# A change to a kernel

A Trainium2 kernel in raw Bass. Each change is traced through the code before it is run; then its result is given, and at the end why.

## The inputs

The reference program's inputs, by name, type and shape:

~~~text
x: float32 [32, 64, 256]
ctx_2048: float32 [32, 64, 256]
mask_BxS2_bf1: bool [32, 64]
L0_attn_wq: float32 [256, 256]
L0_attn_bq: float32 [256]
L0_attn_wk: float32 [256, 256]
L0_attn_bk: float32 [256]
L0_attn_wv: float32 [256, 256]
L0_attn_bv: float32 [256]
L0_attn_wo: float32 [256, 256]
L0_attn_bo: float32 [256]
L0_xattn_Wq: float32 [256, 256]
L0_xattn_Wk: float32 [256, 64]
L0_xattn_Wv: float32 [256, 64]
L0_xattn_Wo: float32 [256, 256]
L0_ffn_gate_w: float32 [8, 256]
L0_ffn_w_gate: float32 [8, 256, 176]
L0_ffn_w_up: float32 [8, 256, 176]
L0_ffn_w_down: float32 [8, 176, 256]
L0_ffn_shgate_w: float32 [256]
L0_ffn_shw_gate: float32 [256, 352]
L0_ffn_shw_up: float32 [256, 352]
L0_ffn_shw_down: float32 [352, 256]
~~~

## The kernel

This version passes the check below. Parts that the changes do not touch are left out, as marked.

~~~python
from contextlib import ExitStack
import numpy as np
import concourse.bass as bass
from concourse import mybir
F32 = mybir.dt.float32
U32 = mybir.dt.uint32
I32 = mybir.dt.int32
U8 = mybir.dt.uint8
BF16 = mybir.dt.bfloat16
F32R = mybir.dt.float32r
ALU = mybir.AluOpType
ACT = mybir.ActivationFunctionType
AX = mybir.AxisListType
P = 128
B, S, D = 32, 64, 256
TILES = B * S // P
KC = D // P
HEADS, DH = 16, 16
GROUPS = 4
SEQS = P // S
HALF = HEADS // 2
NE, H = 8, 176
HC = H // 2
# ... lines 24 to 31 stand in the diff
W_SHUP = W_SHGATE + KC * HS
W_SHDOWN = W_SHUP + KC * HS
W_END = W_SHDOWN + 3 * D
# ... lines 35 to 41 stand in the diff
LN_EPS = 1e-5
DEN_EPS = 1e-8
BIG = float(np.finfo(np.float32).max)
def wait(eng, sem, count):
    if isinstance(count, int) and count <= 0:
        return
    eng.wait_ge(sem, count)
def has(t, ahead):
    return not isinstance(t, int) or 0 <= t + ahead < TILES
def splits(t):
    return not isinstance(t, int) or 0 <= t - FIRST_SPLIT < W_PARTS
def attention_iterations(eng, body, last, before_0, before_1):
# ... lines 54 to 59 left out
    with eng.Fori(0, len(STEADY) // 2) as pair:
# ... lines 61 to 65 left out
def spread(ap, axis, n):
    shape = list(ap.shape)
    shape[axis] = n
    return ap.broadcast_to(shape)
def build(nc, a, out):
    with ExitStack() as ctx:
        def sb(name, shape, dt=F32):
            return ctx.enter_context(nc.sbuf_tensor(name, shape, dt))
        def sem(name):
            return ctx.enter_context(nc.semaphore(name))
        ident = sb("ident", [P, P])
        neg_half = sb("neg_half", [P, 1])
        eps = sb("eps", [P, 1])
# ... lines 79 to 85 stand in the diff
        ones8 = sb("ones8", [P, NE])
# ... lines 87 to 93 stand in the diff
        st3 = sb("st3", [P, 6])
        mv3 = sb("mv3", [P, 2])
        neg_mean3 = sb("neg_mean3", [P, 1])
        ve3 = sb("ve3", [P, 1])
        rs3 = sb("rs3", [P, TILES])
        nb3 = sb("nb3", [P, TILES])
        xn3 = sb("xn3", [P, 2, D])
        lg = sb("lg", [P, TILES, NE + 1])
        nmx = sb("nmx", [P, TILES])
        lgs = sb("lgs", [P, TILES, NE])
        pe8 = sb("pe8", [P, TILES, NE])
        psum8 = sb("psum8", [P, TILES])
        prec8 = sb("prec8", [P, TILES])
        prob = sb("prob", [P, TILES, NE])
        prob2 = sb("prob2", [P, TILES, NE])
        is_top = sb("is_top", [P, TILES, NE])
# ... lines 110 to 113 left out
        w_choice = sb("w_choice", [P, 2, TILES])
        hot = sb("hot", [P, 2, TILES, NE])
        hot_b = sb("hot_b", [P, 2, TILES * NE], BF16)
        in_tile = sb("in_tile", [P, NE, TILES])
        upto = sb("upto", [P, NE, TILES])
        rowf = sb("rowf", [P, TILES, NE])
        row_x = sb("row_x", [P, 2, TILES, NE])
        posf = sb("posf", [P, 2, TILES])
        pos = sb("pos", [P, TILES, 2], U32)
        cnt_i = sb("cnt_i", [P, NE], I32)
        til_i = sb("til_i", [P, NE], I32)
        til = sb("til", [P, NE])
        cum = sb("cum", [P, NE])
        first = sb("first", [P, NE])
# ... lines 128 to 133 stand in the diff
            def sb_attn(name, shape, dt=F32):
                return attention.enter_context(nc.sbuf_tensor(name, shape, dt))
            wq = sb_attn("wq", [P, KC, D])
            wkv = sb_attn("wkv", [P, KC, 2 * D])
            wo = sb_attn("wo", [P, KC, D])
            bq1 = sb_attn("bq1", [P, KC])
# ... lines 140 to 150 left out
            mask_u8 = sb_attn("mask_u8", [P, TILES, S], U8)
# ... lines 152 to 181 left out
            w_route = sb_attn("w_route", [P, KC, ROUTE])
            xn3T = sb_attn("xn3T", [P, KC, P])
            alibi = sb_attn("alibi", [P, HEADS * S])
            key_off = sb_attn("key_off", [P, TILES, S])
            bias_t = sb_attn("bias_t", [P, HEADS * S])
            sc = sb_attn("sc", [P, HEADS * S])
# ... lines 188 to 194 stand in the diff
        s_gg = sb("s_gg", [P, HS])
# ... lines 196 to 202 stand in the diff
        e_h = sb("e_h", [P, 2, H])
# ... lines 204 to 214 stand in the diff
        EX, EG, EH, ED = 0, 2, 4, 6
        names = """x_first x_rest w_self w_cross const_in ident_in heads_in mask_in ctx_in w_out consts_v consts_p early_exp
            ln1_st ln1_mv ln1_ve ln1_rs ln1_done xn1T_mm xn1T_ready kv_mm q_mm k1_ready ke_ready kf_ready
            v_ready q1_ready qe_ready qf_ready kvs_mm kvs_ready numden_mm den_ready rden_ready o_ready oT_mm oT_ready
            attn_mm xbo_ready x1_ready
            ln2_st ln2_mv ln2_ve ln2_rs ln2_done xcT_mm xcT_ready ckv_mm q2_mm kbd_ready vbd_ready q2T_ready
            scores_mm bias_ready sc_ready smax_ready sub_ready exp_ready rsum_ready o2_ready o2T_mm
# ... lines 222 to 239 stand in the diff
        def alone(eng, passed):
            eng.sem_inc(passed, 1)
        block = ctx.enter_context(nc.Block())
        @block.sync
        def _(sp):
            sp.dma_start(x_all[:, 0:2, :], x_d[:, 0:2, :]).then_inc(sm["x_first"], 16)
# ... lines 246 to 252 left out
            sp.dma_start(x_all[:, 2:TILES, :], x_d[:, 2:TILES, :]).then_inc(sm["x_rest"], 16)
# ... lines 254 to 259 left out
            sp.dma_start(xwo[:, :, :], a["xwo"]).then_inc(sm["w_cross"], 16)
            sp.dma_start(row_head[:, :], a["row_head"]).then_inc(sm["mask_in"], 16)
            sp.dma_start(row_half[:, :], a["row_half"]).then_inc(sm["mask_in"], 16)
            sp.dma_start(alibi[:, :], a["alibi"]).then_inc(sm["mask_in"], 16)
            for s in range(SEQS):
                src = bass.AP(a["mask"].tensor, a["mask"].offset + s * S, [[0, S], [SEQS * S, TILES], [1, S]])
# ... lines 266 to 277 stand in the diff
            def next_weights(c, half):
                wait(sp, sm["w_lo_ready"], c - 1)
                sp.dma_start(w_stage[:, half, :], a["w_ffn"][:, bass.ds(c * W_PART, W_PART)]).then_inc(sm[f"w_part{half}"], 16)
            def zero_rows(part):
                sp.dma_start(xs_d[bass.ds(part * (ZERO_TILES * P), ZERO_TILES * P), :].rearrange("(n p) d -> p n d", p=P),
                             spread(zeros[:, :].rearrange("p (o d) -> p o d", o=1), 1, ZERO_TILES)).then_inc(sm["zeroed"], 16)
# ... lines 284 to 287 left out
            with sp.Fori(0, W_PARTS // 2 - 1) as pair:
# ... lines 289 to 291 left out
                next_ctx(c + 2)
                next_weights(c + 1, 1)
                zero_rows(pair)
            for t in range(W_PARTS + 1, TILES):
                next_ctx(t)
# ... lines 297 to 324 stand in the diff
            nc.gpsimd.memset(eps[:, :], LN_EPS).then_inc(sm["consts_p"], 1)
            pool.wait_ge(sm["consts_p"], 2)
            def rstd(mv, ve, rs, mv_sem, ve_sem, rs_sem, n):
                pool.wait_ge(mv_sem, n)
                nc.gpsimd.tensor_tensor(ve, mv, eps[:, :], ALU.add).then_inc(ve_sem, 1)
# ... lines 330 to 337 left out
            def rstd3(t):
                wait(pool, sm["ln3_rs"], t)
                rstd(mv3[:, 1:2], ve3[:, :], rs3[:, bass.ds(t, 1)], sm["ln3_mv"], sm["ln3_ve"], sm["ln3_rs"], t + 1)
                pool.wait_ge(sm["neg_mean_ready"], t + 1)
                pool.wait_ge(sm["ln3_rs"], t + 1)
                nc.gpsimd.tensor_tensor(nb3[:, bass.ds(t, 1)], neg_mean3[:, :], rs3[:, bass.ds(t, 1)], ALU.mult).then_inc(sm["ln3_nb"], 1)
            def add_bo(t):
                pool.wait_ge(sm["ln1_done"], t + 1)
                xt = x_all[:, bass.ds(t, 1), :].rearrange("p t d -> p (t d)")
                nc.gpsimd.tensor_tensor(xt, xt, bo[:, :], ALU.add).then_inc(sm["xbo_ready"], 1)
            def score_bias(t):
                wait(pool, sm["sc_ready"], t)
                ko = spread(key_off[:, bass.ds(t, 1), :], 1, HEADS)
                nc.gpsimd.tensor_tensor(bias_t[:, :].rearrange("p (h k) -> p h k", h=HEADS),
                                        alibi[:, :].rearrange("p (h k) -> p h k", h=HEADS), ko,
                                        ALU.add).then_inc(sm["bias_ready"], 1)
            def subtract_max(t):
                pool.wait_ge(sm["smax_ready"], t + 1)
                v = sc[:, :].rearrange("p (h k) -> p h k", h=HEADS)
                nc.gpsimd.tensor_tensor(v, v, spread(smax[:, :].rearrange("p (h o) -> p h o", o=1), 2, S),
                                        ALU.subtract).then_inc(sm["sub_ready"], 1)
            def split_low(c, half):
                pool.wait_ge(sm["w_hi_ready"], c + 1)
                cols = bass.ds(c * W_PART, W_PART)
# ... lines 362 to 378 left out
            nc.gpsimd.memset(zeros[:, :], 0.0).then_inc(sm["zeros_ready"], 1)
# ... lines 380 to 385 left out
            attention_iterations(pool, body, TILES + 3, before_0, before_1)
            pool.wait_ge(sm["const_in"], 16 * W_CONST)
            pool.wait_ge(sm["zeroed"], 16 * (W_PARTS // 2 - 1))
            pool.wait_ge(sm["xT_mm"], TILES)
            nc.gpsimd.tensor_copy(x_send[:, :, :, D:D + 1].rearrange("p t r o -> p t (r o)"), out_rows[:, :, :]
# ... lines 391 to 396 stand in the diff
                for r in range(2):
# ... lines 398 to 416 stand in the diff
            def transpose_x(t):
                pe.wait_ge(sm["ln1_done"], t + 1)
                for k in range(KC):
                    mm = T.transpose(ps[:, A0, k * P:(k + 1) * P], xn1[:, k * P:(k + 1) * P], ident[:, :])
                mm.then_inc(sm["xn1T_mm"], 1)
# ... lines 422 to 432 left out
            def key_value(t):
# ... lines 434 to 437 left out
                for s in range(SEQS):
                    rows = slice(s * S, (s + 1) * S)
# ... lines 440 to 445 left out
            def query_kv(t):
                pe.wait_ge(sm["kvs_ready"], t + 1)
                pe.wait_ge(sm["qf_ready"], t + 1)
                for c in range(2):
                    for s in range(SEQS):
                        mm = T.matmul(ps[s * S:(s + 1) * S, A1, c * (P + HALF):(c + 1) * (P + HALF)],
                                      qf[:, c, s * S:(s + 1) * S], kv_bd[:, s, c, :], start=True, stop=True)
# ... lines 453 to 472 left out
            def project_ctx(t):
# ... lines 474 to 480 left out
                for s in range(SEQS):
                    for r in range(2):
                        for k in range(KC):
                            mm = T.matmul(ps[r * S:(r + 1) * S, B2, 256 + s * S:256 + (s + 1) * S],
                                          xcT[:, KC + k, s * S:(s + 1) * S], xwv[:, k, :],
# ... lines 486 to 494 left out
            def scores(t, c):
# ... lines 496 to 502 left out
                for j in range(4):
                    q = slice(32 * j, 32 * j + 32)
                    for s in range(SEQS):
                        mm = T.matmul(ps[s * S:(s + 1) * S, B0 + j, c * P:(c + 1) * P],
                                      q2T[q, c, s * S:(s + 1) * S], k_bd[q, c, :, s * S:(s + 1) * S],
# ... lines 508 to 516 left out
            def probs_values(t, q):
# ... lines 518 to 520 left out
                for c in range(2):
                    for j in range(4):
                        for s in range(SEQS):
                            col = (c * 4 + j) * 2 * (DH + 1)
                            mm = T.matmul(ps[s * S:(s + 1) * S, A3, col:col + 2 * (DH + 1)],
                                          prT[:, 2 * j + c, s * S:(s + 1) * S],
# ... lines 527 to 553 left out
            def keep_warm(bank, n):
                for _ in range(n):
                    T.matmul(ps[:, bank, 0:D], zeros[:, 0:P], zeros[:, 0:D], start=True, stop=True)
# ... lines 557 to 606 left out
            def before_1():
                pe.wait_ge(sm["w_cross"], 16 * W_CROSS)
                pe.wait_ge(sm["const_in"], 16 * W_CONST)
# ... lines 610 to 619 left out
            pe.wait_ge(sm["w_lo_ready"], W_PARTS)
            pe.wait_ge(sm["x2_ready"], TILES)
            pe.wait_ge(sm["logits_ready"], TILES)
            def ranks():
                pe.wait_ge(sm["hotb_ready"], 1)
                for r in range(2):
                    T.matmul(ps[:, LG, 0:NE * TILES], before_b[:, :], hot_b[:, r, :], start=(r == 0), stop=(r == 1))
                for r in range(2):
                    mm = T.matmul(ps[:, LG, NE * TILES:2 * NE * TILES], ones_b[:, :], hot_b[:, r, :], start=(r == 0), stop=(r == 1))
                mm.then_inc(sm["rank_mm"], 1)
# ... lines 630 to 649 left out
            def shared_down(t, p):
                pe.wait_ge(sm["s_hl_ready"], t + 1)
                wait(pe, sm["x3_ready"], t)
# ... lines 653 to 671 left out
            with pe.Fori(1, TILES // 2 - 1) as pair:
# ... lines 673 to 677 left out
            def expert_of(i):
                return pe.value_load(slot_ei[0:1, i:i + 1], min_val=0, max_val=NE - 1)
            def transpose_slots(i, q):
# ... lines 681 to 683 left out
                for k in range(KC):
                    mm = T.transpose(ps[:, EX + p, k * P:(k + 1) * P], xs[:, q, k * P:(k + 1) * P], ident[:, :])
                mm.then_inc(sm["e_xT_mm"], 1)
            def gate_up(i, p, e):
                pe.wait_ge(sm["e_xl_ready"], i + 1)
                wait(pe, sm["e_h_ready"], i - 1)
                for k in range(KC):
                    mm = product(ps[:, EG + p, 0:2 * H], xh[:, p, k, :], xl[:, p, k, :], slice(0, P),
                                 bass.ds(e * (KC * 2 * H) + (W_GU + k * 2 * H), 2 * H), k == 0, k == KC - 1)
                mm.then_inc(sm["gu_mm"], 1)
            def transpose_h(i, p):
                pe.wait_ge(sm["e_h_ready"], i + 1)
                wait(pe, sm["e_hl_ready"], i - 1)
                for c in range(2):
                    mm = T.transpose(ps[0:HC, EH + p, c * P:(c + 1) * P], e_h[:, p, c * HC:(c + 1) * HC], ident[:, :])
                mm.then_inc(sm["e_hT_mm"], 1)
            def expert_down(i, p, e):
                pe.wait_ge(sm["e_hl_ready"], i + 1)
                wait(pe, sm["e_y_ready"], i - 1)
                for c in range(2):
                    mm = product(ps[:, ED + p, 0:D], e_hh[:, p, c, :], e_hl[:, p, c, :], slice(0, HC),
                                 bass.ds(e * (2 * D) + (W_DOWN + c * D), D), c == 0, c == 1)
                mm.then_inc(sm["e_down_mm"], 1)
            pe.wait_ge(sm["slots_ready"], 1)
# ... lines 708 to 713 left out
            for i in range(SLOT_TILES + 2):
                p = i % 2
                if i < SLOT_TILES:
# ... lines 717 to 720 left out
                if i == 2:
                    pe.wait_ge(sm["x3_ready"], TILES)
                if 1 <= i <= SLOT_TILES:
                    transpose_h(i - 1, 1 - p)
                if i + 2 < SLOT_TILES:
# ... lines 726 to 729 left out
        def _(act):
# ... lines 731 to 774 left out
            def split_high(c, half):
                act.wait_ge(sm[f"w_part{half}"], 8 * (c - half) + 16)
                A.activation(w_hi[:, bass.ds(c * W_PART, W_PART)], w_stage[:, half, :], ACT.Copy).then_inc(sm["w_hi_ready"], 1)
            def normalise3(t, out_ap):
                return A.activation(out_ap, x_all[:, bass.ds(t, 1), :].rearrange("p t d -> p (t d)"), ACT.Identity,
                                    bias=nb3[:, bass.ds(t, 1)], scale=rs3[:, bass.ds(t, 1)])
# ... lines 781 to 843 left out
            def send_rows(t):
                for r in range(2):
                    normalise3(t, x_send[:, bass.ds(t, 1), r, 0:D].rearrange("p t d -> p (t d)")).then_inc(sm["rows_ready"], 1)
# ... lines 847 to 876 left out
            A.activation(sgt[:, :], lg[:, :, NE:NE + 1].rearrange("p t o -> p (t o)"), ACT.Tanh, scale=0.5).then_inc(sm["sgt_ready"], 1)
            act.wait_ge(sm["lgs_ready"], 1)
            A.activation(pe8[:, :, :], lgs[:, :, :], ACT.Exp).then_inc(sm["pe8_ready"], 1)
# ... lines 880 to 883 left out
            with act.Fori(1, TILES // 2 - 2) as pair:
# ... lines 885 to 894 left out
            def expert_tanh(i, p):
                act.wait_ge(sm["gu_mm"], i + 1)
                wait(act, sm["e_gg_ready"], i - 1)
                A.activation(e_th[:, p, :], ps[:, EG + p, 0:H], ACT.Tanh, scale=0.5).then_inc(sm["e_th_ready"], 1)
            def h_high(i, p):
                act.wait_ge(sm["e_hT_mm"], i + 1)
                wait(act, sm["e_down_mm"], i - 1)
# ... lines 902 to 908 stand in the diff
                expert_tanh(i, p)
                if prev:
                    h_high(i - 1, 1 - p)
                if nxt2:
                    slots_high(i + 2, p)
                if prev2:
                    copy_y(i - 2, (q + 2) % 4)
            slots_high(0, 0)
            slots_high(1, 1)
# ... lines 918 to 939 stand in the diff
            def xt(t):
                return x_all[:, bass.ds(t, 1), :].rearrange("p t d -> p (t d)")
            V.memset(minus_one[:, :], -1.0).then_inc(sm["consts_v"], 1)
            V.memset(vo[:, :, 32:33], 1.0).then_inc(sm["consts_v"], 1)
            def ln1_stats(t):
# ... lines 945 to 947 left out
                V.bn_stats(st1[:, :], xt(t)).then_inc(sm["ln1_st"], 1)
# ... lines 949 to 951 left out
            def ln1_norm(t):
                v.wait_ge(sm["ln1_rs"], t + 1)
                wait(v, sm["xn1T_mm"], t)
                V.tensor_scalar(xn1[:, :], xt(t), mv1[:, 0:1], rs1[:, :], ALU.subtract, ALU.mult).then_inc(sm["ln1_done"], 1)
            def k_v_bias(t):
                v.wait_ge(sm["kv_mm"], t + 1)
                wait(v, sm["kf_ready"], t)
                V.tensor_tensor(k1[:, :], ps[:, A2, 0:D], bkv[:, 0:D], ALU.add).then_inc(sm["k1_ready"], 1)
                wait(v, sm["kvs_mm"], t)
                V.tensor_tensor(vo[:, :, 0:32], ps[:, A2, D:2 * D].rearrange("p (g e) -> p g e", e=32),
                                bkv[:, D:2 * D].rearrange("p (g e) -> p g e", e=32), ALU.add).then_inc(sm["v_ready"], 1)
# ... lines 963 to 973 left out
            def block_diagonal(t):
                v.wait_ge(sm["kvs_mm"], t + 1)
                wait(v, sm["numden_mm"], t)
                for s in range(SEQS):
                    g = ps[:, (A2, A1)[s], 0:66].rearrange("p (c o e) -> p c o e", o=1, e=33)
                    bm = spread(block_mask[:, :].rearrange("p (o j e) -> p o j e", o=1, e=32), 1, 2)
                    oh = spread(own_head[:, :].rearrange("p (o j) -> p o j", o=1), 1, 2)
                    V.tensor_tensor(kv_bd[:, s, :, 0:P].rearrange("p c (j e) -> p c j e", e=32),
                                    spread(g[:, :, :, 0:32], 2, 4), bm, ALU.mult)
                    last = V.tensor_tensor(kv_bd[:, s, :, P:P + HALF],
                                           spread(g[:, :, :, 32:33].rearrange("p c o e -> p c (o e)"), 2, HALF), oh, ALU.mult)
                last.then_inc(sm["kvs_ready"], 1)
            def divide(t):
                nd = ps[:, A1, 0:2 * (P + HALF)].rearrange("p (c n) -> p c n", c=2)
                v.wait_ge(sm["numden_mm"], t + 1)
                V.tensor_scalar(den[:, :, :], nd[:, :, P:P + HALF], DEN_EPS, None, ALU.add).then_inc(sm["den_ready"], 1)
# ... lines 990 to 993 left out
                V.tensor_tensor(o[:, :].rearrange("p (c h e) -> p c h e", c=2, e=DH),
                                nd[:, :, 0:P].rearrange("p c (h e) -> p c h e", e=DH),
                                spread(rden[:, :, :].rearrange("p c (h o) -> p c h o", o=1), 3, DH),
                                ALU.mult).then_inc(sm["o_ready"], 1)
            def residual1(t):
                v.wait_ge(sm["attn_mm"], t + 1)
                v.wait_ge(sm["xbo_ready"], t + 1)
                V.tensor_tensor(xt(t), ps[:, A1, 0:D], xt(t), ALU.add).then_inc(sm["x1_ready"], 1)
            def ln2_stats(t):
# ... lines 1003 to 1006 left out
                V.bn_stats(st2[:, :], xt(t)).then_inc(sm["ln2_st"], 1)
# ... lines 1008 to 1010 left out
            def ln2_norm(t):
                v.wait_ge(sm["ln2_rs"], t + 1)
                wait(v, sm["xcT_mm"], t)
                V.tensor_scalar(xn2[:, :], xt(t), mv2[:, 0:1], rs2[:, :], ALU.subtract, ALU.mult).then_inc(sm["ln2_done"], 1)
            def score_add(t):
# ... lines 1016 to 1018 left out
                V.tensor_tensor(sc[:, :].rearrange("p (j c) -> p j c", j=4), ps[:, B0:B3 + 1, 0:256],
                                bias_t[:, :].rearrange("p (j c) -> p j c", j=4), ALU.add).then_inc(sm["sc_ready"], 1)
# ... lines 1021 to 1025 left out
            def scale_values(t):
# ... lines 1027 to 1031 left out
                V.tensor_tensor(o2[:, :].rearrange("p (h e) -> p h e", e=DH), nd[:, :, 0:DH],
                                spread(rsum[:, :].rearrange("p (h o) -> p h o", o=1), 2, DH), ALU.mult).then_inc(sm["o2_ready"], 1)
            def residual2(t):
                v.wait_ge(sm["xo_mm"], t + 1)
                V.tensor_tensor(xt(t), ps[:, A3, 0:D], xt(t), ALU.add).then_inc(sm["x2_ready"], 1)
            def ln3_stats(t):
                v.wait_ge(sm["x2_ready"], t + 1)
                alone(v, sm["dve_passed"])
                V.bn_stats(st3[:, :], xt(t)).then_inc(sm["ln3_st"], 1)
# ... lines 1041 to 1045 left out
            def negate_mean3(t):
                v.wait_ge(sm["ln3_mv"], t + 1)
                wait(v, sm["ln3_nb"], t)
                V.tensor_scalar(neg_mean3[:, :], mv3[:, 0:1], -1.0, None, ALU.mult).then_inc(sm["neg_mean_ready"], 1)
            def keep_logits(t):
                v.wait_ge(sm["route_mm"], t + 1)
                V.tensor_copy(lg[:, bass.ds(t, 1), :].rearrange("p t e -> p (t e)"), ps[:, B2, 0:ROUTE]
                              ).then_inc(sm["logits_ready"], 1)
            def cross_constants():
                v.wait_ge(sm["w_cross"], 16 * W_CROSS)
                v.wait_ge(sm["mask_in"], 16 * W_MASK)
                V.tensor_copy(xwk_rep[:, :, :, :, :].rearrange("p k g h d -> p (k g) h d"),
                              spread(xwk[:, :, :].rearrange("p k (g o d) -> p (k g) o d", g=GROUPS, o=1), 2, HEADS // GROUPS)
                              ).then_inc(sm["consts_v"], 1)
                for h in range(2):
                    V.tensor_copy(v_bd[:, :, :, h, DH:DH + 1].rearrange("p q g o -> p (q g) o"),
                                  spread(row_half[:, h:h + 1].rearrange("p (g o) -> p g o", o=1), 1, 2 * SEQS * GROUPS)
                                  ).then_inc(sm["consts_v"], 1)
                V.tensor_scalar(key_off[:, :, :], mask_u8[:, :, :], -1.0, BIG, ALU.add, ALU.mult).then_inc(sm["consts_v"], 1)
# ... lines 1065 to 1103 left out
            V.tensor_scalar(bkv[:, 0:D], bkv[:, 0:D], 1.0, None, ALU.add).then_inc(sm["consts_v"], 1)
            V.tensor_scalar(bq1[:, :], bq1[:, :], 1.0, None, ALU.add).then_inc(sm["consts_v"], 1)
# ... lines 1106 to 1112 left out
            v.wait_ge(sm["const_in"], 16 * W_CONST)
            V.tensor_copy(before_b[:, :], before[:, :]).then_inc(sm["consts_v"], 1)
# ... lines 1115 to 1123 left out
            def chained(ins):
                step[0] += 1
                ins.then_inc(sm["routing"], 1)
                v.wait_ge(sm["routing"], step[0])
            def by_expert(ap):
                return spread(ap.rearrange("p (t o) -> p t o", o=1), 2, NE)
            def by_tile(ap):
                return spread(ap.rearrange("p (o e) -> p o e", o=1), 1, TILES)
            def shared_h(t, p):
                v.wait_ge(sm["s_th_ready"], t + 1)
                V.scalar_tensor_tensor(out=s_gg[:, :], in0=s_th[:, :], scalar=1.0, in1=ps[:, GT + p, 0:HS],
                                       op0=ALU.add, op1=ALU.mult).then_inc(sm["s_gg_ready"], 1)
# ... lines 1136 to 1138 left out
                V.scalar_tensor_tensor(out=s_h[:, p, :], in0=s_gg[:, :], scalar=sg4[:, bass.ds(t, 1)], in1=ps[:, UP + p, 0:HS],
                                       op0=ALU.mult, op1=ALU.mult).then_inc(sm["s_h_ready"], 1)
# ... lines 1141 to 1146 left out
            def residual3(t):
                v.wait_ge(sm["s_down_mm"], t + 1)
                V.tensor_tensor(xt(t), ps[:, DN, 0:D], xt(t), ALU.add).then_inc(sm["x3_ready"], 1)
# ... lines 1150 to 1160 left out
            chained(V.tensor_reduce(nmx[:, :], lg[:, :, 0:NE], AX.X, ALU.max))
            V.tensor_tensor(lgs[:, :, :], lg[:, :, 0:NE], by_expert(nmx[:, :]), ALU.subtract).then_inc(sm["lgs_ready"], 1)
            v.wait_ge(sm["sgt_ready"], 1)
            V.tensor_scalar(sg4[:, :], sgt[:, :], 1.0, 0.25, ALU.add, ALU.mult).then_inc(sm["sg4_ready"], 1)
            v.wait_ge(sm["pe8_ready"], 1)
            chained(V.tensor_reduce(psum8[:, :], pe8[:, :, :], AX.X, ALU.add))
            chained(V.reciprocal(prec8[:, :], psum8[:, :]))
            chained(V.tensor_tensor(prob[:, :, :], pe8[:, :, :], by_expert(prec8[:, :]), ALU.mult))
            for r, pr_r in enumerate((prob, prob2)):
                chained(V.tensor_reduce(top[:, r, :], pr_r[:, :, :], AX.X, ALU.max))
                chained(V.tensor_tensor(is_top[:, :, :], pr_r[:, :, :], by_expert(top[:, r, :]), ALU.is_equal))
                chained(V.tensor_tensor(is_top[:, :, :], is_top[:, :, :], by_tile(rev8[:, :]), ALU.mult))
                chained(V.tensor_reduce(top_e[:, :], is_top[:, :, :], AX.X, ALU.max))
                chained(V.tensor_tensor(hot[:, r, :, :], by_expert(top_e[:, :]), by_tile(rev8[:, :]), ALU.is_equal))
                if r == 0:
                    v.wait_ge(sm["sg4_ready"], 1)
                    shared(0, 0, False, False, True)
                    chained(V.scalar_tensor_tensor(out=prob2[:, :, :], in0=hot[:, 0, :, :], scalar=-2.0, in1=prob[:, :, :],
                                                   op0=ALU.mult, op1=ALU.add))
            V.tensor_copy(hot_b[:, :, :], hot[:, :, :, :].rearrange("p r t e -> p r (t e)")).then_inc(sm["hotb_ready"], 1)
            chained(V.tensor_tensor(tsum[:, :], top[:, 0, :], top[:, 1, :], ALU.add))
# ... lines 1182 to 1187 stand in the diff
            chained(V.tensor_tensor_scan(upto[:, :, :].rearrange("p e t -> p (e t)"), not_first[:, :, :].rearrange("p e t -> p (e t)"),
                                         in_tile[:, :, :].rearrange("p e t -> p (e t)"), 0.0, ALU.mult, ALU.add))
            chained(V.tensor_scalar(cnt_i[:, :], upto[:, :, TILES - 1:TILES].rearrange("p e o -> p (e o)"), float(P - 1), None, ALU.add))
            chained(V.tensor_scalar(til_i[:, :], cnt_i[:, :], 7, None, ALU.logical_shift_right))
            chained(V.tensor_copy(til[:, :], til_i[:, :]))
            chained(V.tensor_tensor_scan(cum[:, :], ones8[:, :], til[:, :], 0.0, ALU.mult, ALU.add))
            chained(V.tensor_tensor(first[:, :], cum[:, :], til[:, :], ALU.subtract))
            chained(V.tensor_tensor(upto[:, :, :], upto[:, :, :], in_tile[:, :, :], ALU.subtract))
            chained(V.scalar_tensor_tensor(out=rowf[:, :, :], in0=by_tile(first[:, :]), scalar=float(P),
                                           in1=upto[:, :, :].rearrange("p e t -> p t e"), op0=ALU.mult, op1=ALU.add))
            chained(V.tensor_tensor(rowf[:, :, :], rowf[:, :, :], ps[:, LG, 0:NE * TILES].rearrange("p (t e) -> p t e", e=NE), ALU.add))
            for r in range(2):
                chained(V.tensor_tensor(row_x[:, r, :, :], hot[:, r, :, :], rowf[:, :, :], ALU.mult))
            shared(2, 0, True, True, True)
            chained(V.tensor_reduce(posf[:, :, :], row_x[:, :, :, :], AX.X, ALU.add))
            V.tensor_copy(pos[:, :, :], posf[:, :, :].rearrange("p r t -> p t r")).then_inc(sm["pos_ready"], 1)
            def slot_table():
                slots_x = spread(iota_slot[:, :].rearrange("p (i o) -> p i o", o=1), 2, NE)
                chained(V.tensor_tensor(ge[:, :, :], slots_x, spread(cum[0:1, :].rearrange("p (o e) -> p o e", o=1), 1, SLOT_TILES),
# ... lines 1207 to 1212 stand in the diff
                t = 2 * pair
                shared(t, 0, True, True, True)
                shared(t + 1, 1, True, True, True)
            shared(TILES - 2, 0, True, True, True)
            shared(TILES - 1, 1, True, True, False)
            def slots_low(i, p):
# ... lines 1219 to 1231 stand in the diff
                V.tensor_tensor(e_hl[:, p, :, :].rearrange("p c t -> p (c t)"), ps[0:HC, EH + p, 0:2 * P],
# ... lines 1233 to 1245 stand in the diff
                    slots_low(i + 2, p)
            slots_low(0, 0)
            slots_low(1, 1)
            residual3(TILES - 2)
            sh_low(TILES - 1, 1)
            experts(0, 0, False, True)
# ... lines 1252 to 1279 stand in the diff
    from concourse.bass_utils import run_bass_kernel_spmd as _run
    i = {k: np.asarray(v) for k, v in inputs.items()}
    def chunks(w, c=KC):
        return np.ascontiguousarray(w.reshape(c, w.shape[0] // c, w.shape[1]).transpose(1, 0, 2))
    def experts(w, c):
        return np.ascontiguousarray(w.reshape(NE, c, w.shape[1] // c, w.shape[2]).transpose(2, 0, 1, 3))
    pos = np.arange(P)
    slopes = (2.0 ** (-8.0 / HEADS * np.arange(1, HEADS + 1))).astype(np.float32)
    order = [c * 8 + j * 2 + h for j in range(4) for c in range(2) for h in range(2)]
    rel = (np.arange(S)[None, :] - (pos % S)[:, None]).astype(np.float32)
    alibi = slopes[order][None, :, None] * rel[:, None, :]
    w_ffn = np.zeros((P, W_ALL), np.float32)
    w_ffn[:, W_GU:W_DOWN] = experts(np.concatenate([i["L0_ffn_w_gate"], i["L0_ffn_w_up"]], 2), KC).reshape(P, -1)
    w_ffn[:HC, W_DOWN:W_SHGATE] = experts(i["L0_ffn_w_down"], 2).reshape(HC, -1)
    w_ffn[:, W_SHGATE:W_SHUP] = chunks(i["L0_ffn_shw_gate"]).reshape(P, -1)
    w_ffn[:, W_SHUP:W_SHDOWN] = chunks(i["L0_ffn_shw_up"]).reshape(P, -1)
    w_ffn[:, W_SHDOWN:W_SHDOWN + 2 * D] = chunks(i["L0_ffn_shw_down"][:2 * P]).reshape(P, -1)
    w_ffn[:HS_LAST, W_SHDOWN + 2 * D:W_END] = i["L0_ffn_shw_down"][2 * P:]
    arrays = {
        "x": i["x"], "ctx": i["ctx_2048"], "mask": i["mask_BxS2_bf1"].view(np.uint8),
        "ident": np.eye(P, dtype=np.float32),
        "own_head": (pos[:, None] // DH == np.arange(HALF)[None, :]).astype(np.float32),
        "block_mask": (pos[:, None] // DH == pos[None, :] // DH).astype(np.float32),
# ... lines 1303 to 1310 stand in the diff
        "before": (pos[:, None] < pos[None, :]).astype(np.float32),
        "wq": chunks(i["L0_attn_wq"].T), "wkv": chunks(np.concatenate([i["L0_attn_wk"].T, i["L0_attn_wv"].T], 1)),
        "wo": chunks(i["L0_attn_wo"].T),
        "bq": np.ascontiguousarray(i["L0_attn_bq"].reshape(KC, P).T),
        "bkv": np.concatenate([i["L0_attn_bk"], i["L0_attn_bv"]]), "bo": i["L0_attn_bo"],
        "xwq": chunks(i["L0_xattn_Wq"]), "xwk": chunks(i["L0_xattn_Wk"]), "xwv": chunks(i["L0_xattn_Wv"]),
        "xwo": chunks(i["L0_xattn_Wo"]),
        "w_route": chunks(np.concatenate([i["L0_ffn_gate_w"].T, i["L0_ffn_shgate_w"][:, None]], 1)),
        "w_ffn": w_ffn,
    }
    nc = _bacc.Bacc("TRN2", target_bir_lowering=False, num_devices=1)
    args, feeds = {}, {}
# ... lines 1323 to 1329 stand in the diff
~~~

## The check

Each version is built for the chip and then run in the instruction-level simulator with its race detector on. The run must end, and the outputs must be finite and agree with the reference within bounds. A version can fail by a data race, a semaphore race, a deadlock, NaN or inf, wrong values, a read of memory that it has not written, or a refusal by the build. The simulator fills memory that was never written with NaN and refuses most reads of bytes that still belong to an earlier tile.

## Change 1, to the kernel above

~~~diff
--- before.py
+++ after.py
@@ -24,8 +24,9 @@
 HS = 352
 HS_LAST = HS - 2 * P
 ROUTE = NE + 1
-SLOT_TILES = 2 * TILES + NE
-SPARE = SLOT_TILES * P
+ROW_TILES = 2 * TILES + NE
+SLOT_TILES = ROW_TILES - 1
+ROW = D + 2
 W_GU = 0
 W_DOWN = W_GU + NE * KC * 2 * H
 W_SHGATE = W_DOWN + NE * 2 * D
@@ -35,7 +36,7 @@
 FIRST_SPLIT = 2
 W_PARTS = 12
 WARM_UP = 10
-ZERO_TILES = SLOT_TILES // (W_PARTS // 2 - 1)
+ZERO_TILES = ROW_TILES // (W_PARTS // 2 - 1)
 W_PART = -(-W_END // (2 * W_PARTS)) * 2
 W_ALL = W_PART * W_PARTS
 STEADY = range(6, TILES - 2)
@@ -79,7 +80,7 @@
         early = sb("early", [P, 1])
         minus_one = sb("minus_one", [P, 1])
         out_rows = sb("out_rows", [P, TILES, 2])
-        spare_rows = sb("spare_rows", [P, SLOT_TILES])
+        dump_row = sb("dump_row", [P, 1])
         rev8 = sb("rev8", [P, NE])
         not_first = sb("not_first", [P, NE, TILES])
         iota_slot = sb("iota_slot", [1, SLOT_TILES])
@@ -87,7 +88,7 @@
         before = sb("before", [P, P])
         before_b = sb("before_b", [P, P], BF16)
         ones_b = sb("ones_b", [P, P], BF16)
-        zeros = sb("zeros", [P, D + 1])
+        zeros = sb("zeros", [P, ROW])
         w_hi = sb("w_hi", [P, W_ALL], F32R)
         w_lo = sb("w_lo", [P, W_ALL], F32R)
         x_all = sb("x_all", [P, TILES, D])
@@ -128,6 +129,8 @@
         ge = sb("ge", [1, SLOT_TILES, NE])
         slot_e = sb("slot_e", [1, SLOT_TILES])
         slot_ei = sb("slot_ei", [1, SLOT_TILES], I32)
+        turn = sb("turn", [1, SLOT_TILES])
+        turn_i = sb("turn_i", [1, SLOT_TILES], I32)
         sgt = sb("sgt", [P, TILES])
         sg4 = sb("sg4", [P, TILES])
         with ExitStack() as attention:
@@ -188,7 +191,7 @@
             pr = sb_attn("pr", [P, HEADS * S])
             prT = sb_attn("prT", [P, 8, P])
             w_stage = sb_attn("w_stage", [P, 2, W_PART])
-        x_send = sb("x_send", [P, TILES, 2, D + 1])
+        x_send = sb("x_send", [P, TILES, 2, ROW])
         xh = sb("xh", [P, 2, KC, P], F32R)
         xl = sb("xl", [P, 2, KC, P], F32R)
         s_th = sb("s_th", [P, HS])
@@ -196,7 +199,7 @@
         s_h = sb("s_h", [P, 2, HS])
         s_hh = sb("s_hh", [P, 2, 3, P], F32R)
         s_hl = sb("s_hl", [P, 2, 3, P], F32R)
-        xs = sb("xs", [P, 4, D + 1])
+        xs = sb("xs", [P, 4, ROW])
         out_row = sb("out_row", [P, 4], U32)
         e_th = sb("e_th", [P, 2, H])
         e_gg = sb("e_gg", [P, 2, H])
@@ -204,11 +207,7 @@
         e_hh = sb("e_hh", [HC, 2, 2, P], F32R)
         e_hl = sb("e_hl", [HC, 2, 2, P], F32R)
         e_y = sb("e_y", [P, 4, D])
-        yg = sb("yg", [P, 4, 2, D])
-        y1 = sb("y1", [P, 2, D])
-        y2 = sb("y2", [P, 4, D])
-        xs_d = nc.dram_tensor("xs_rows", (SLOT_TILES * P, D + 1), F32).ap()
-        y_d = nc.dram_tensor("y_rows", (SPARE + 2 * B * S, D), F32).ap()
+        xs_d = nc.dram_tensor("xs_rows", (ROW_TILES * P, ROW), F32).ap()
         ps = ctx.enter_context(nc.psum_tensor("ps", [P, 8, 512], F32))
         A0, A1, A2, A3, B0, B1, B2, B3 = range(8)
         TX, GT, UP, HT, DN, LG = 0, 1, 3, 5, 6, 7
@@ -222,18 +221,17 @@
             prT_mm prT_ready pv_mm o2T_ready xo_mm x2_ready
             w_part0 w_part1 w_hi_ready w_lo_ready zeros_ready zeroed
             ln3_st ln3_mv neg_mean_ready ln3_ve ln3_rs ln3_nb ln3_done xT_mm xn3T_ready route_mm logits_ready
-            routing lgs_ready pe8_ready sgt_ready sg4_ready hotb_ready rank_mm pos_ready slots_ready sent
+            routing lgs_ready pe8_ready sgt_ready sg4_ready hotb_ready rank_mm pos_ready slots_ready turns_ready weights_ready sent
             s_x_ready rows_ready s_xT_mm s_xh_ready s_xl_ready s_gate_mm s_up_mm
             s_th_ready s_gg_ready s_h_ready hT_mm s_hh_ready s_hl_ready s_down_mm x3_ready
             xs_in0 xs_in1 xs_in2 xs_in3
             e_xT_mm e_xh_ready e_xl_ready gu_mm e_th_ready e_gg_ready e_h_ready e_hT_mm e_hh_ready e_hl_ready
-            e_down_mm e_y_ready ys_out0 ys_out1 ys_out2 ys_out3 out_rows_ready out_row_ready y_in0 y_in1 y_in2 y_in3 y1_ready y_ready
-            stored0 stored1 stored2 stored3
+            e_down_mm e_y_ready added0 added1 added2 added3 out_rows_ready out_row_ready dump_zeroed x3_stored
             dve_passed act_passed pe_passed pool_passed"""
         sm = {n: sem(n) for n in names.split()}
         x_d = a["x"].rearrange("b s d -> (b s) d").rearrange("(t p) d -> p t d", p=P)
         ctx_d = a["ctx"].rearrange("b s d -> (b s) d")
-        out_d = out.rearrange("b s d -> (b s) d")
+        out_d = out
         def bcast(vec, n):
             return bass.AP(vec.tensor, vec.offset, [[0, P], [1, n]])
         W_SELF, W_OUT, W_CROSS, W_MASK, W_CONST = 4, 2, 4, 3 + SEQS, 7
@@ -266,12 +264,13 @@
                 sp.dma_start(mask_u8[s * S:(s + 1) * S, :, :], src).then_inc(sm["mask_in"], 16)
             sp.dma_start(w_route[:, :, :], a["w_route"]).then_inc(sm["const_in"], 16)
             sp.dma_start(out_rows[:, :, :], a["out_rows"]).then_inc(sm["const_in"], 16)
-            sp.dma_start(spare_rows[:, :], a["spare_rows"]).then_inc(sm["const_in"], 16)
+            sp.dma_start(dump_row[:, :], a["dump_row"]).then_inc(sm["const_in"], 16)
             sp.dma_start(rev8[:, :], a["rev8"]).then_inc(sm["const_in"], 16)
             sp.dma_start(not_first[:, :, :].rearrange("p e t -> p (e t)"), a["not_first"]).then_inc(sm["const_in"], 16)
             sp.dma_start(iota_slot[:, :], a["iota_slot"]).then_inc(sm["const_in"], 16)
             sp.dma_start(before[:, :], a["before"]).then_inc(sm["const_in"], 16)
             sp.wait_ge(sm["zeros_ready"], 1)
+            sp.dma_start(out_d[0:P, :], zeros[:, 0:D]).then_inc(sm["dump_zeroed"], 16)
             def next_ctx(t):
                 sp.wait_ge(sm["xcT_mm"], t)
                 sp.dma_start(ctx_sb[:, :], ctx_d[bass.ds(t * P, P), :]).then_inc(sm["ctx_in"], 16)
@@ -297,28 +296,28 @@
             def load_slots(i, q):
                 wait(sp, sm["e_xT_mm"], i - 3)
                 wait(sp, sm["out_row_ready"], i - 3)
+                wait(sp, sm["e_h_ready"], i - 3)
                 sp.dma_start(xs[:, q, :], xs_d[bass.ds(i * P, P), :]).then_inc(sm[f"xs_in{q}"], 16)
+            def store_x3(t):
+                sp.wait_ge(sm["x3_ready"], t + 1)
+                sp.dma_start(out_d[P + t * P:2 * P + t * P, :], x_all[:, t, :]).then_inc(sm["x3_stored"], 16)
+            for t in range(TILES - 2):
+                store_x3(t)
             sp.wait_ge(sm["sent"], 2 * 16 * TILES)
             for i in range(4):
                 load_slots(i, i)
+            for t in range(TILES - 2, TILES):
+                store_x3(t)
             with sp.Fori(1, SLOT_TILES // 4) as quad:
                 i = 4 * quad
                 for q in range(4):
                     load_slots(i + q, q)
-            def load_y(t, q):
-                wait(sp, sm["y_ready"], t - 3)
-                sp.dma_start(yg[:, q, :, :], y_d[bass.ds(t * 2 * P + SPARE, 2 * P), :].rearrange("(p r) d -> p r d", r=2)
-                             ).then_inc(sm[f"y_in{q}"], 16)
+            for i in range(SLOT_TILES // 4 * 4, SLOT_TILES):
+                load_slots(i, i % 4)
             for q in range(4):
-                sp.wait_ge(sm[f"ys_out{q}"], 4 * SLOT_TILES)
-            for t in range(4):
-                load_y(t, t)
-            with sp.Fori(1, TILES // 4) as quad:
-                t = 4 * quad
-                for q in range(4):
-                    load_y(t + q, q)
-            for q in range(4):
-                sp.wait_ge(sm[f"stored{q}"], 4 * TILES)
+                sp.wait_ge(sm[f"added{q}"], 16 * len(range(q, SLOT_TILES, 4)))
+            sp.wait_ge(sm["x3_stored"], 16 * TILES)
+            sp.wait_ge(sm["dump_zeroed"], 16)
         @block.gpsimd
         def _(pool):
             nc.gpsimd.memset(neg_half[:, :], -0.5).then_inc(sm["consts_p"], 1)
@@ -391,6 +390,7 @@
                                   ).then_inc(sm["out_rows_ready"], 1)
             pool.wait_ge(sm["out_rows_ready"], 1)
             pool.wait_ge(sm["pos_ready"], 1)
+            pool.wait_ge(sm["weights_ready"], 1)
             alone(pool, sm["pool_passed"])
             for t in range(TILES):
                 pool.wait_ge(sm["rows_ready"], 2 * (t + 1))
@@ -398,19 +398,22 @@
                     nc.gpsimd.indirect_dma_start(
                         out=xs_d[:, :], out_offset=bass.IndirectOffsetOnAxis(ap=pos[:, t, r:r + 1], axis=0),
                         in_=x_send[:, t, r, :], in_offset=None).then_inc(sm["sent"], 16)
-            def scatter_out(i, q):
+            def add_out(i, q):
                 pool.wait_ge(sm["out_row_ready"], i + 1)
                 pool.wait_ge(sm["e_y_ready"], i + 1)
+                turned = pool.value_load(turn_i[0:1, i:i + 1], min_val=0, max_val=16) if i > 4 else 16
+                for j in range(max(i - 3, 0), i):
+                    before = j // 4
+                    pool.wait_ge(sm[f"added{j % 4}"], 16 * before + (turned if before else 16))
                 alone(pool, sm["pool_passed"])
                 nc.gpsimd.indirect_dma_start(
-                    out=y_d[:, :], out_offset=bass.IndirectOffsetOnAxis(ap=out_row[:, q:q + 1], axis=0),
-                    in_=e_y[:, q, :], in_offset=None).then_inc(sm[f"ys_out{q}"], 16)
-            for i in range(4):
-                scatter_out(i, i)
-            with pool.Fori(1, SLOT_TILES // 4) as quad:
-                i = 4 * quad
-                for q in range(4):
-                    scatter_out(i + q, q)
+                    out=out_d[:, :], out_offset=bass.IndirectOffsetOnAxis(ap=out_row[:, q:q + 1], axis=0),
+                    in_=e_y[:, q, :], in_offset=None, compute_op=ALU.add).then_inc(sm[f"added{q}"], 16)
+            pool.wait_ge(sm["turns_ready"], 1)
+            pool.wait_ge(sm["dump_zeroed"], 16)
+            pool.wait_ge(sm["x3_stored"], 16 * TILES)
+            for i in range(SLOT_TILES):
+                add_out(i, i % 4)
         @block.tensor
         def _(pe):
             T = nc.tensor
@@ -902,7 +905,7 @@
                 A.activation(e_hh[:, p, :, :].rearrange("p c t -> p (c t)"), ps[0:HC, EH + p, 0:2 * P], ACT.Copy).then_inc(sm["e_hh_ready"], 1)
             def copy_y(i, q):
                 act.wait_ge(sm["e_down_mm"], i + 1)
-                wait(act, sm[f"ys_out{q}"], 4 * (i - q))
+                wait(act, sm[f"added{q}"], 4 * (i - q))
                 A.activation(e_y[:, q, :], ps[:, ED + q % 2, 0:D], ACT.Copy).then_inc(sm["e_y_ready"], 1)
             def experts(i, q, prev, prev2, nxt2):
                 p = q % 2
@@ -918,22 +921,15 @@
             sh_high(TILES - 1, 1)
             for i in range(8):
                 experts(i, i % 4, i >= 1, i >= 2, True)
-            with act.Fori(2, SLOT_TILES // 4 - 1) as quad:
+            with act.Fori(2, SLOT_TILES // 4) as quad:
                 i = 4 * quad
                 for q in range(4):
                     experts(i + q, q, True, True, True)
-            for q in range(4):
-                experts(SLOT_TILES - 4 + q, q, True, True, q < 2)
-            h_high(SLOT_TILES - 1, 1)
-            copy_y(SLOT_TILES - 2, 2)
-            copy_y(SLOT_TILES - 1, 3)
-            def store_out(t, q):
-                act.wait_ge(sm["y_ready"], t + 1)
-                act.dma_start(out_d[bass.ds(t * P, P), :], y2[:, q, :]).then_inc(sm[f"stored{q}"], 16)
-            with act.Fori(0, TILES // 4) as quad:
-                t = 4 * quad
-                for q in range(4):
-                    store_out(t + q, q)
+            for i in range(SLOT_TILES // 4 * 4, SLOT_TILES):
+                experts(i, i % 4, True, True, i + 2 < SLOT_TILES)
+            h_high(SLOT_TILES - 1, (SLOT_TILES - 1) % 2)
+            copy_y(SLOT_TILES - 2, (SLOT_TILES - 2) % 4)
+            copy_y(SLOT_TILES - 1, (SLOT_TILES - 1) % 4)
         @block.vector
         def _(v):
             V = nc.vector
@@ -1182,6 +1178,8 @@
             chained(V.reciprocal(trec[:, :], tsum[:, :]))
             chained(V.tensor_tensor(w_choice[:, :, :], top[:, :, :], spread(trec[:, :].rearrange("p (o t) -> p o t", o=1), 1, 2),
                                     ALU.mult))
+            V.tensor_scalar(x_send[:, :, :, D + 1:D + 2].rearrange("p t r o -> p t (r o)"),
+                            w_choice[:, :, :].rearrange("p r t -> p t r"), 0.5, None, ALU.mult).then_inc(sm["weights_ready"], 1)
             shared(1, 1, True, False, True)
             v.wait_ge(sm["rank_mm"], 1)
             chained(V.tensor_copy(in_tile[:, :, :], ps[:, LG, NE * TILES:2 * NE * TILES].rearrange("p (t e) -> p e t", e=NE)))
@@ -1207,6 +1205,8 @@
                                         ALU.is_ge))
                 chained(V.tensor_reduce(slot_e[:, :], ge[:, :, :], AX.X, ALU.add))
                 V.tensor_scalar(slot_ei[:, :], slot_e[:, :], float(NE - 1), None, ALU.min).then_inc(sm["slots_ready"], 1)
+                chained(V.tensor_tensor(turn[:, 1:], slot_e[:, 1:], slot_e[:, 0:SLOT_TILES - 1], ALU.not_equal))
+                V.tensor_scalar(turn_i[:, 1:], turn[:, 1:], 16.0, None, ALU.mult).then_inc(sm["turns_ready"], 1)
             slot_table()
             shared(3, 1, True, True, True)
             with v.Fori(2, TILES // 2 - 1) as pair:
@@ -1219,13 +1219,13 @@
                 v.wait_ge(sm["e_xh_ready"], i + 1)
                 V.tensor_tensor(xl[:, p, :, :].rearrange("p c t -> p (c t)"), ps[:, EX + p, 0:D],
                                 xh[:, p, :, :].rearrange("p c t -> p (c t)").bitcast(F32), ALU.subtract).then_inc(sm["e_xl_ready"], 1)
-            def expert_h(i, p):
+            def expert_h(i, p, q):
                 v.wait_ge(sm["e_th_ready"], i + 1)
                 V.scalar_tensor_tensor(out=e_gg[:, p, :], in0=e_th[:, p, :], scalar=1.0, in1=ps[:, EG + p, 0:H],
                                        op0=ALU.add, op1=ALU.mult).then_inc(sm["e_gg_ready"], 1)
                 v.wait_ge(sm["e_gg_ready"], i + 1)
                 wait(v, sm["e_hT_mm"], i - 1)
-                V.scalar_tensor_tensor(out=e_h[:, p, :], in0=e_gg[:, p, :], scalar=0.5, in1=ps[:, EG + p, H:2 * H],
+                V.scalar_tensor_tensor(out=e_h[:, p, :], in0=e_gg[:, p, :], scalar=xs[:, q, D + 1:D + 2], in1=ps[:, EG + p, H:2 * H],
                                        op0=ALU.mult, op1=ALU.mult).then_inc(sm["e_h_ready"], 1)
             def h_low(i, p):
                 v.wait_ge(sm["e_hh_ready"], i + 1)
@@ -1233,13 +1233,13 @@
                                 e_hh[:, p, :, :].rearrange("p c t -> p (c t)").bitcast(F32), ALU.subtract).then_inc(sm["e_hl_ready"], 1)
             def rows_out(i, q):
                 v.wait_ge(sm[f"xs_in{q}"], 4 * (i - q) + 16)
-                wait(v, sm[f"ys_out{q}"], 4 * (i - q))
-                V.tensor_tensor(out_row[:, q:q + 1], xs[:, q, D:D + 1], spare_rows[:, bass.ds(i, 1)], ALU.max
+                wait(v, sm[f"added{q}"], 4 * (i - q))
+                V.tensor_tensor(out_row[:, q:q + 1], xs[:, q, D:D + 1], dump_row[:, :], ALU.max
                                 ).then_inc(sm["out_row_ready"], 1)
             def experts(i, q, prev, nxt2):
                 p = q % 2
                 rows_out(i, q)
-                expert_h(i, p)
+                expert_h(i, p, q)
                 if prev:
                     h_low(i - 1, 1 - p)
                 if nxt2:
@@ -1252,28 +1252,13 @@
             residual3(TILES - 1)
             for i in range(1, 4):
                 experts(i, i, True, True)
-            with v.Fori(1, SLOT_TILES // 4 - 1) as quad:
+            with v.Fori(1, SLOT_TILES // 4) as quad:
                 i = 4 * quad
                 for q in range(4):
                     experts(i + q, q, True, True)
-            for q in range(4):
-                experts(SLOT_TILES - 4 + q, q, True, q < 2)
-            h_low(SLOT_TILES - 1, 1)
-            def combine(t, q):
-                p = q % 2
-                v.wait_ge(sm[f"y_in{q}"], 4 * (t - q) + 16)
-                V.scalar_tensor_tensor(out=y1[:, p, :], in0=yg[:, q, 0, :], scalar=w_choice[:, 0, bass.ds(t, 1)], in1=xt(t),
-                                       op0=ALU.mult, op1=ALU.add).then_inc(sm["y1_ready"], 1)
-                v.wait_ge(sm["y1_ready"], t + 1)
-                wait(v, sm[f"stored{q}"], 4 * (t - q))
-                V.scalar_tensor_tensor(out=y2[:, q, :], in0=yg[:, q, 1, :], scalar=w_choice[:, 1, bass.ds(t, 1)], in1=y1[:, p, :],
-                                       op0=ALU.mult, op1=ALU.add).then_inc(sm["y_ready"], 1)
-            for t in range(4):
-                combine(t, t)
-            with v.Fori(1, TILES // 4) as quad:
-                t = 4 * quad
-                for q in range(4):
-                    combine(t + q, q)
+            for i in range(SLOT_TILES // 4 * 4, SLOT_TILES):
+                experts(i, i % 4, True, i + 2 < SLOT_TILES)
+            h_low(SLOT_TILES - 1, (SLOT_TILES - 1) % 2)
 def kernel(**inputs):
     import concourse.bacc as _bacc
     from concourse import mybir as _mybir
@@ -1303,8 +1288,8 @@
         "row_head": ((pos[:, None] % 32) // DH == np.arange(2)[None, :]).astype(np.float32),
         "row_half": (pos[:, None] // S == np.arange(2)[None, :]).astype(np.float32),
         "alibi": np.ascontiguousarray(alibi.reshape(P, HEADS * S)),
-        "out_rows": (2 * (np.arange(TILES)[None, :, None] * P + pos[:, None, None]) + np.arange(2) + SPARE).astype(np.float32),
-        "spare_rows": (np.arange(SLOT_TILES)[None, :] * P + pos[:, None]).astype(np.float32),
+        "out_rows": (P + np.arange(TILES)[None, :, None] * P + pos[:, None, None] + np.zeros(2)).astype(np.float32),
+        "dump_row": pos[:, None].astype(np.float32),
         "rev8": np.tile(NE - np.arange(NE, dtype=np.float32), (P, 1)),
         "not_first": np.tile((np.arange(NE * TILES) % TILES > 0).astype(np.float32), (P, 1)),
         "iota_slot": np.arange(SLOT_TILES, dtype=np.float32)[None],
@@ -1323,7 +1308,7 @@
     for name, arr in arrays.items():
         feeds[f"in_{name}_dram"] = arr
         args[name] = nc.dram_tensor(f"in_{name}_dram", arr.shape, _mybir.dt.from_np(arr.dtype), kind="ExternalInput").ap()
-    out = nc.dram_tensor("out_0_dram", (B, S, D), F32, kind="ExternalOutput").ap()
+    out = nc.dram_tensor("out_0_dram", (P + B * S, D), F32, kind="ExternalOutput").ap()
     build(nc, args, out)
     r = _run(nc, [feeds], core_ids=[0])
-    return r.results[0]["out_0_dram"]
+    return r.results[0]["out_0_dram"][P:].reshape(B, S, D)
~~~

### Trace

1. Hunks in order.
- Constants: TILES is 16, ROW_TILES 40, SLOT_TILES 39, ROW 258, ZERO_TILES 40//5 = 8.
- SBUF: `dump_row` replaces `spare_rows`; `zeros`, `x_send` and `xs` widen; `turn`, `turn_i` are new; `yg`, `y1`, `y2` go.
- DRAM: `y_d` goes; `xs_d` is (5120, 258); `out_d` is (2176, 256).
- Semaphores: `turns_ready`, `weights_ready`, `added0..3`, `dump_zeroed`, `x3_stored` are new; `ys_out`, `y_in`, `stored` and others go.
- SP: zeroes rows 0..127 of `out_d`, stores x3 there, loads 39 slots, has new final waits.
- Pool: `add_out` accumulates into `out_d`.
- ACT and DVE: loops recut for 39 tiles, expert weight folded into `e_h`, combine removed, turn table added.
- Host: dump indices p, output rows 128 + token, the result sliced from row P.

2. Are 39 tiles enough? There are 4096 routed rows and 8 experts. The sum of ceil(c/128) is at most (4096 + 8*127)//128 = 5112//128 = 39. Five zeroing steps of 8 tiles cover all 40 tiles of `xs_d`.

3. Loop trips. ACT runs 0..7, then Fori(2, 9) gives 8..35, then 36, 37, 38. Preparation of i+2 reaches 37 in the loop, and i = 36 prepares 38. DVE runs 0, 1..3, 4..35, 36..38. SP loads 0..3, 4..35, 36..38. The tail parity is 38 % 2 = 0. Final waits are 160, 160, 160, 144, matching 10, 10, 10 and 9 adds. The counts agree.

4. New column D+1 of `x_send`. DVE writes it from `w_choice`, which `chained` has already completed, and increments `weights_ready`. Pool runs `pool.wait_ge(sm["weights_ready"], 1)` before the row scatters. ACT writes 0:D and Pool column D, so the writes are disjoint. `x_send` is allocated after the attention tensors. Before this write DVE has consumed all routing logits, ACT's `pe8_ready` and results of `shared(0, ...)`, which follows PE's wait for all `w_lo_ready`. The printed waits place the write after the attention work.

5. Does a later load overwrite a weight still being read? `expert_h` reads `xs[:, q, D + 1:D + 2]`. The new `wait(sp, sm["e_h_ready"], i - 3)` makes load i wait for h(i-4), the previous tenant of that slot. `rows_out` has already waited for the load. The operands are fp32 with one PSUM tensor input, and the pointer scalar is in SBUF.

6. Can SP lock up? It first waits for x3 of tiles 0..13, then `sent`, loads slots 0..3, and stores x3 of 14 and 15. `residual3(14)` follows `slots_low(0)` and `slots_low(1)`; `residual3(15)` follows `experts(0, ...)`, which needs slots 0 and 2. Those loads precede the two stores. Pool waits for `x3_stored` at 256 before add 0, but tile 0 needs no `added` wait on DVE or ACT. No cycle appears in printed lines; part of PE's slot loop is left out.

7. `x3_stored` is shared by 16 DMAs, but only the full 256 is awaited, so partial increments cannot mislead. `dump_zeroed` is awaited at 16. Both precede the first accumulate.

8. Semaphore arithmetic in `add_out`. At i = 3, j = 0, 1, 2 are all awaited at 16. At i = 5, j = 2, 3 have before = 0 and are awaited at 16; j = 4 is awaited at 16 + turned. At i = 38, j = 35, 36, 37 are awaited at 128, 144, 144 plus turned. Could increments of j meet the lower threshold before j-4 ends? Add j follows `e_y_ready`, and `copy_y(j)` first waits `4 * (j - q)`, the full count of earlier adds on that semaphore. Only those increments supply it.

9. `turn_i` column 0 is never written, but `value_load` runs only for i > 4, after `turns_ready`. `turn` reads `slot_e` after a chained reduction. Registers hold 0 or 16.

10. Accumulate order for real tokens. A token's two choices lie in different experts, hence different tiles. Where `slot_e` changes, turned is 16 and i-3..i-1 are completely awaited; i-4 and older are covered by the `copy_y` wait. After such a turn, in-flight tiles share one expert, and their real rows are disjoint. This part is ordered.

11. What of unused rows? A zero row has column D = 0, so `ALU.max` with `dump_row` gives index p. Every unused row at partition p, in every tile, goes to row p of `out_d`. Within one DMA the indices are unique. Between an expert's partial last tile and the next expert's tile, the turn orders them.

12. What of tiles past the last expert? `slot_e[i]` counts experts with i >= cum. For every i at or past the total it is 8, so `not_equal` gives 0 after the first of them; only `slot_ei` is clipped to 7. If the total is 36, tiles 36, 37, 38 are all empty. At 36 turned is 16. At 37 turned is 0, and tile 36 (j%4 = 0, before = 9) is awaited at 144, which is met by adds 0..32. Add 36 may be in flight while add 37 accumulates into the same rows 0..127. Add 38 likewise has no wait for 36 or 37.

13. Does another line order them? `e_y_ready` and `out_row_ready` carry no wait for add i-1 or i-2. Pool issue order does not serve: the Trainium skill's DMA page says two DMAs through the same engine are not ordered, and that an accumulating DMA beside another access of the same bytes must wait for the earlier DMA's semaphore. The removed `spare_rows` gave each tile its own spare rows (i*P + p), so this overlap is new.

14. How many empty tiles? The total ranges from 32 to 39; two empty ones need a total of at most 37. Eight partial tiles averaging half full give about 36, so two or three are likely. The colliding values are finite zeros (zero x and zero weight), and the host drops rows 0..127, so wrong values do not follow.

15. Weighing. Token rows, slot reuse, counts and space close. The remaining fault is unordered read-modify-write of the dump rows by consecutive empty tiles. It is expected to be met as a DRAM data race, if the detector resolves the indirect addresses; if not, the harmless values would let the version pass.

Verdict before the run: it fails with a data race (chance of passing: 45 in 100).

### Result

The version failed with a data race.

~~~text
RaceCondition: Single-core race (core 0)
READ(out_0_dram) without proper synchronization with prior op WRITE(out_0_dram) that updates added3 to 144, but this READ only waited on added3 >= 128. Both are SDMA packets (numbered per (queue, engine) ring, over the whole run, in the order their producers registered them): prior is packet #67 on SWDGE queue 0 (qPoolDynamic) engine 0; current is packet #68 on SWDGE queue 0 (qPoolDynamic) engine 0: same ring (engine 0), but no packet from #67 up to (not including) #68 carries DMB, and a bit on the later packet itself orders nothing before it. Remedy: DMB on the earlier packet (or one between  [cut]
Prior Instruction I-1405 :  PL DMACopy out=[dt.float32@out_0_dram_set:[[256, 2176], [1, 256]]] in=[dt.float32@e_y_set+768:[[1024, 128], [1, 256]], dt.uint32@out_row_set+3:[[4, 128], [1, 1]], R[Pool_last_index_1403]] queue=qPoolDynamic mode=Copy oob_is_err=True cce_op=AluOpType.add single_packet=False ant_dge_precooked=False  update:S[added3]+=16
Current Instruction I-1425 :  PL DMACopy out=[dt.float32@out_0_dram_set:[[256, 2176], [1, 256]]] in=[dt.float32@e_y_set:[[1024, 128], [1, 256]], dt.uint32@out_row_set:[[4, 128], [1, 1]], R[Pool_last_index_1423]] queue=qPoolDynamic mode=Copy oob_is_err=True cce_op=AluOpType.add single_packet=False ant_dge_precooked=False  update:S[added0]+=16
~~~

## Trying a fix

Step 12 names this fault; here it strikes one pair earlier. I-1405 brings `added3` to 144, so it is add 35; I-1425 updates `added0` and awaits only `added3` >= 128, so it is add 36 with `turned` 0. Tile 36 repeats an eight. A repair can make every empty tile turn.

~~~diff
--- before.py
+++ after.py
@@ -1206,5 +1206,6 @@
                 chained(V.tensor_reduce(slot_e[:, :], ge[:, :, :], AX.X, ALU.add))
                 V.tensor_scalar(slot_ei[:, :], slot_e[:, :], float(NE - 1), None, ALU.min).then_inc(sm["slots_ready"], 1)
-                chained(V.tensor_tensor(turn[:, 1:], slot_e[:, 1:], slot_e[:, 0:SLOT_TILES - 1], ALU.not_equal))
+                chained(V.scalar_tensor_tensor(out=turn[:, 1:], in0=slot_e[:, 0:SLOT_TILES - 1], scalar=float(NE - 1),
+                                               in1=slot_e[:, 1:], op0=ALU.min, op1=ALU.not_equal))
                 V.tensor_scalar(turn_i[:, 1:], turn[:, 1:], 16.0, None, ALU.mult).then_inc(sm["turns_ready"], 1)
             slot_table()
~~~

An empty tile has `slot_e` 8, while its predecessor clipped to 7 never equals it, so `turned` is 16 and all three earlier adds are awaited in full. Between real tiles the clip changes nothing. Add 36 awaits 144 on `added3`; add 38 awaits 160 on `added0` and `added1`. Those adds are issued earlier, so no cycle arises. The remaining risks are a refusal of the operation pair and values that the race hid, both small. Chance of passing: 88 in 100.

The patched version passed the check.

The run confirms that the `min` clip closes the reported race and that outputs and build hold; the patched version was not run on a chip. It cures the fault: adds of empty tiles still share rows 0..127, but each now waits for the three before it. It gives up their overlap. `dump_row` and the zeroed rows could be mended instead, with a separate block of dump rows for each `q`.

## Why change 1 failed

The Trainium skill's DMA page decides it: an accumulate must wait for the earlier DMA's semaphore when both touch the same bytes. Before the change, `spare_rows` gave each tile its own rows and nothing accumulated.

On a chip the bytes do race, but every value is zero and the host drops those rows, so the printed code shows only the checker objecting (not run).

The trace in hindsight. Steps 11 to 13 decided it, and they hold. Step 12 worked an example with a total of 36; the run's pair is 35/36, so the total is at most 35, likely exactly 35, with four empty tiles. Step 14's "two or three are likely" was an estimate. Step 15's doubt about indirect addresses is likely settled: earlier same-expert adds with `turned` 0 went unreported. Steps 4 and 6 lean partly on left-out PE lines; the patched version keeps those parts and passes.

To carry over. When a change turns scattered writes into accumulating DMAs and skips waits between tiles of equal expert, check padding rows and wholly empty tiles too: their shared dump rows need an order or a separate block for each add in flight.
